# A change to a kernel

A Trainium2 kernel in raw Bass. Each change is traced through the code before it is run; then its result is given, and at the end why.

## The inputs

The reference program's inputs, by name, type and shape:

~~~text
r_dense_features: float32 [2048, 128]
ids: int32 [2048, 26]
tbl_0: float32 [1250, 128]
tbl_1: float32 [12500, 128]
tbl_2: float32 [1250, 128]
tbl_3: float32 [1250, 128]
tbl_4: float32 [125000, 128]
tbl_5: float32 [1250, 128]
tbl_6: float32 [1000, 128]
tbl_7: float32 [1000, 128]
tbl_8: float32 [1250, 128]
tbl_9: float32 [1000, 128]
tbl_10: float32 [12500, 128]
tbl_11: float32 [12500, 128]
tbl_12: float32 [1000, 128]
tbl_13: float32 [1250, 128]
tbl_14: float32 [1000, 128]
tbl_15: float32 [1000, 128]
tbl_16: float32 [1250, 128]
tbl_17: float32 [1000, 128]
tbl_18: float32 [1000, 128]
tbl_19: float32 [1250, 128]
tbl_20: float32 [1000, 128]
tbl_21: float32 [1000, 128]
tbl_22: float32 [12500, 128]
tbl_23: float32 [1250, 128]
tbl_24: float32 [12500, 128]
tbl_25: float32 [12500, 128]
W_top1: float32 [479, 512]
b_top1: float32 [512]
W_top2: float32 [512, 256]
b_top2: float32 [256]
W_top3: float32 [256, 1]
~~~

## The kernel

This version passes the check below. Parts that the changes do not touch are left out, as marked.

~~~python
import concourse.bass as bass
from concourse import mybir
from contextlib import ExitStack
BATCH = 2048
DIM = 128
TABLE_ROWS = [1250, 12500, 1250, 1250, 125000, 1250, 1000, 1000, 1250, 1000, 12500, 12500, 1000,
              1250, 1000, 1000, 1250, 1000, 1000, 1250, 1000, 1000, 12500, 1250, 12500, 12500]
N_TABLES = len(TABLE_ROWS)
FEATURES = N_TABLES + 1
HIDDEN1 = 512
HIDDEN2 = 256
TILE = 128
N_TILES = BATCH // TILE
SLOTS = 2
# ... lines 15 to 21 stand in the diff
N_GATHERED = len(GATHERED_TABLES)
TABLE_ORDER = GATHERED_TABLES + ONEHOT_TABLES
SPLIT = N_GATHERED + 1
OH_ROWS = 8
OH_PARTS = SMALL // OH_ROWS
OH_HALVES = 1
HALF_ROWS = OH_ROWS // OH_HALVES
HALVES = N_ONEHOT * OH_HALVES
ONEHOT_BUFS = 3
EARLY_TABLES = 3
LOAD_PARTS = 112
# ... lines 33 to 48 stand in the diff
          (3, 1, 0), (15, 1, 69), (18, 1, 102),
          (6, 2, 0), (9, 2, 60), (21, 2, 111)]
KT_BLOCKS = [[m for m in BLOCKS if m[1] == kt] for kt in range(PAIR_KT)]
BLOCKS.sort()
KT_ROWS = [127, 126, 126, 128]
BIAS_ROW = 126
KT1 = PAIR_KT + 1
# ... lines 56 to 61 stand in the diff
    place = [0] + [t + 1 for t in TABLE_ORDER]
    i, j = sorted((place[f], place[g + 1]))
    return i * (2 * FEATURES - i - 1) // 2 + j - i - 1
def batch_slot(n):
    slot = n % EMB_SLOTS
    return slot, sum(BATCH_SIZES[k % T_BATCHES] for k in range(slot, n + 1, EMB_SLOTS))
def bank_uses(bank, n):
# ... lines 69 to 75 stand in the diff
    ALU = mybir.AluOpType
    ACT = mybir.ActivationFunctionType
    ids_v = ids.rearrange("(p t) f -> p (t f)", t=N_TILES)
    out_v = out.rearrange("(p t) o -> p (t o)", t=N_TILES)
    ctx = ExitStack()
    with ctx:
        def sb(name, shape, dt=fp32):
            return ctx.enter_context(nc.sbuf_tensor(name, shape, dt))
        def pb(name, shape):
            return ctx.enter_context(nc.psum_tensor(name, shape, fp32))
        def sem(name):
            return ctx.enter_context(nc.semaphore(name))
        def over(name, shape):
            with nc.sbuf_tensor(name + "_raw", shape, fp32) as raw:
                pass
            return raw, sb(name + "_low", shape, fp32r)
        def under(name, shape):
            return ctx2.enter_context(nc.sbuf_tensor(name, shape, fp32))
        ids_all = sb("ids_all", [128, N_TILES, N_GATHERED], i32)
        with nc.sbuf_tensor("ids_by_table", [128, GCOLS], i32) as ids_by_table:
# ... lines 96 to 107 stand in the diff
        row_id = sb("row_id", [128, OH_ROWS])
        x1 = sb("x1", [128, KT1, GCOLS])
        x1_high = sb("x1_high", [128, KT1, GCOLS], fp32r)
        x1_low = sb("x1_low", [128, KT1, GCOLS], fp32r)
        h1_high = sb("h1_high", [128, M1, GCOLS], fp32r)
        h1_low = sb("h1_low", [128, M1, GCOLS], fp32r)
        h2 = sb("h2", [128, M2, GCOLS])
        y = sb("y", [128, N_TILES])
        w1_high = sb("w1_high", [128, KT1, HIDDEN1], fp32r)
        w1_raw, w1_low = over("w1", [128, KT1, HIDDEN1])
        w2_high = sb("w2_high", [128, M1, HIDDEN2], fp32r)
        w2_raw, w2_low = over("w2", [128, M1, HIDDEN2])
        w3_sb = sb("w3_sb", [128, M2])
        b2_sb = sb("b2_sb", [128, M2])
        ident = sb("ident", [128, 128])
        ident_r = sb("ident_r", [128, 128], fp32r)
        onehot = sb("onehot", [128, ONEHOT_BUFS, HALF_ROWS, GCOLS], fp32r)
        ps_t = [pb(f"ps_t{i}", [128, PER_BANK * TILE]) for i in range(2)]
        ps_g = [pb(f"ps_g{i}", [128, CHUNK, 128]) for i in range(2)]
# ... lines 127 to 130 left out
        gathered = [sem(f"gathered{i}") for i in range(EMB_SLOTS)]
        dense_loaded = sem("dense_loaded")
        dense_copied = sem("dense_copied")
# ... lines 134 to 139 left out
        setup_done = sem("setup_done")
        ids_casted = sem("ids_casted")
        table_loaded = [sem(f"table_loaded{i}") for i in range(N_ONEHOT)]
# ... lines 143 to 146 left out
        weights_high_made = sem("weights_high_made")
        weights_low_made = sem("weights_low_made")
        ids_spread = sem("ids_spread")
        onehot_made = sem("onehot_made")
        onehot_used = sem("onehot_used")
        products_copied = sem("products_copied")
        transposed = sem("transposed")
# ... lines 154 to 161 stand in the diff
        h1_high_made = sem("h1_high_made")
        h1_low_made = sem("h1_low_made")
        h2_made = sem("h2_made")
        h2_copied = sem("h2_copied")
        y_made = sem("y_made")
        y_copied = sem("y_copied")
        last_weights_loaded = sem("last_weights_loaded")
        last_x1_packed = [sem(f"last_x1_packed{kt}") for kt in range(PAIR_KT)]
        last_h1_made = sem("last_h1_made")
        last_h1_even = sem("last_h1_even")
        last_h1_odd = sem("last_h1_odd")
        last_h2_made = sem("last_h2_made")
# ... lines 174 to 198 stand in the diff
        last_h2_banks = [ps_g[1][:, m * CHUNK // 2, :] for m in range(M2)]
        last_y = ps_g[0][:, 0, 0:SLOTS]
        table_banks = [ps_g[1][0:OH_PARTS, h * CHUNK // 2:(h + 1) * CHUNK // 2, :].rearrange("p k n -> p (k n)")
                       for h in range(2)]
        table_halves = [slice(h * PER_BANK * TILE, (h + 1) * PER_BANK * TILE) for h in range(2)]
        weights = [(w1.rearrange("(k p) n -> p k n", p=128), w1_raw, w1_high, w1_low),
                   (w2.rearrange("(k p) n -> p k n", p=128), w2_raw, w2_high, w2_low)]
        WEIGHT_PARTS = [(0, k, k + 1) for k in range(KT1)] + [(1, k, k + 2) for k in range(0, M1, 2)]
        def weight_bank(n):
            w, first, last = WEIGHT_PARTS[n]
            return ps_m[n % 2][:, :].rearrange("p (k n) -> p k n", k=last - first)
        block = ctx.enter_context(nc.Block())
        @block.sync
        def _(sp):
            sp.dma_start(ids_all[:, :, :].rearrange("p t f -> p (t f)"), ids_v).then_inc(ids_loaded, 16)
            for i in range(N_ONEHOT):
                src = tables[ONEHOT_TABLES[i]].rearrange("(p k) d -> p (k d)", k=OH_ROWS)
                for p in (slice(0, LOAD_PARTS), slice(LOAD_PARTS, OH_PARTS)):
# ... lines 217 to 253 stand in the diff
        @block.gpsimd
        def _(pool):
            pool.memset(ident[:, :], 0.0).then_inc(ident_ready, 1)
            pool.wait_ge(ident_ready, 1)
            pool.affine_select(out=ident[:, :], in_=ident[:, :], compare_op=ALU.not_equal, fill=1.0,
                               base=0, pattern=[[-1, 128]], channel_multiplier=1).then_inc(ident_ready, 1)
            pool.iota(row_id_int[:, :], pattern=[[1, OH_ROWS]], base=0, channel_multiplier=OH_ROWS)\
                .then_inc(row_ids_made, 1)
            pool.wait_ge(ids_loaded, 16)
            for t in range(N_TILES):
                for i in range(T_BATCHES):
                    n = t * T_BATCHES + i
                    slot, _ = batch_slot(n)
                    if n >= EMB_SLOTS:
                        pool.wait_ge(transposed, n - EMB_SLOTS + 1)
                    for k in range(BATCH_SIZES[i]):
                        f = i * PER_BANK + k
                        pool.indirect_dma_start(
# ... lines 272 to 285 stand in the diff
                row = i * GROUPS + q
                nc.tensor.matmul(ps_m[i % 2][:, 0:GCOLS], ident_r[:, row:row + 1].to_broadcast([128, 128]),
                                 ids_cast[:, :], start=True, stop=True).then_inc(ids_spread, 1)
            def onehot_product(q, i):
                if q == 0:
                    pe.wait_ge(table_high_made, i + 1)
# ... lines 292 to 301 stand in the diff
                    for k in range(HALF_ROWS):
                        r = h * HALF_ROWS + k
                        for part in (table_high, table_low):
                            last = nc.tensor.matmul(
                                onehot_rows(q, i, 1), part[:, i, r * DIM:(r + 1) * DIM],
                                onehot[0:OH_PARTS, half % ONEHOT_BUFS, k, :],
                                start=(r == 0 and part is table_high),
                                stop=(r == OH_ROWS - 1 and part is table_low))
                    last.then_inc(onehot_used, 1)
                if i + 3 < N_ONEHOT:
                    pe.wait_ge(onehot_made, q * HALVES + (i + 2) * OH_HALVES)
                    spread_ids(q, i + 3)
            def transpose_batch(q, b, i):
                n = (SLOTS * q + b) * T_BATCHES + i
                slot, count = batch_slot(n)
                pe.wait_ge(gathered[slot], 16 * count)
                if n >= 2:
                    pe.wait_ge(bank_copied[n % 2], bank_uses(n % 2, n))
                for k in range(BATCH_SIZES[i]):
                    last = nc.tensor.transpose(ps_t[n % 2][:, k * TILE:(k + 1) * TILE], emb[:, slot, k, :], ident[:, :])
                last.then_inc(transposed, 1)
            def products_and_transposes(q):
                for i in range(N_ONEHOT):
                    onehot_product(q, i)
                    for k in batches_after(i):
                        transpose_batch(q, 0, k)
            def features_ready(q, b):
                for bank in range(2):
# ... lines 330 to 355 stand in the diff
                    pe.wait_ge(weights_high_made, len(WEIGHT_PARTS))
                    pe.wait_ge(weights_low_made, len(WEIGHT_PARTS))
            def layer1(u, m):
                if m == 1 and u > 0:
                    pe.wait_ge(y_copied, u)
                if m >= 2:
                    pe.wait_ge(h1_low_made, M1 * u + m - 1)
                for kt in range(KT1):
                    n = KT_ROWS[kt]
                    w = slice(m * 128, (m + 1) * 128)
                    last = split_products(h_bank(m), w1_high[0:n, kt, w], w1_low[0:n, kt, w],
                                          x1_high[0:n, kt, :], x1_low[0:n, kt, :], kt == 0, kt == KT1 - 1)
                last.then_inc(h1_made, 1)
            def layer2(u):
                def products(m, kts):
                    w = slice(m * 128, (m + 1) * 128)
                    for kt in kts:
                        last = split_products(h_bank(m), w2_high[:, kt, w], w2_low[:, kt, w],
                                              h1_high[:, kt, :], h1_low[:, kt, :], kt == 0, kt == M1 - 1)
                    return last
# ... lines 376 to 381 left out
            def layer3(u):
# ... lines 383 to 385 left out
                for b in range(SLOTS):
                    for kt in range(M2):
                        last = nc.tensor.matmul(ps_y[:, b:b + 1], h2[:, kt, tile_cols(b)], w3_sb[:, kt:kt + 1],
                                                start=(kt == 0), stop=(kt == M2 - 1))
                last.then_inc(y_made, 1)
            def last_layer1(b, kts):
                for kt in kts:
                    if kt < PAIR_KT and b == 1:
                        pe.wait_ge(last_x1_packed[kt], 16 * len(KT_BLOCKS[kt]))
                    n = KT_ROWS[kt]
                    for m in range(M1):
                        last = nc.tensor.matmul(last_h1_banks[m], w1_last[0:n, kt, m * 128:(m + 1) * 128],
                                                x1[0:n, kt, tile_cols(b)], start=(kt == PAIR_KT), stop=(kt == PAIR_KT - 1))
                        if kt == PAIR_KT - 1:
                            last.then_inc(last_h1_made, 1)
            def last_layer2(b):
                for kt in range(M1):
                    if b == 0:
                        pe.wait_ge(last_h1_odd, kt + 1)
                    elif kt % 2 == 0:
# ... lines 406 to 408 left out
                    for m in range(M2):
                        last = nc.tensor.matmul(last_h2_banks[m], w2_last[:, kt, m * 128:(m + 1) * 128],
                                                h1_last[:, kt, tile_cols(b)], start=(kt == 0), stop=(kt == M1 - 1))
                        if kt == M1 - 1:
                            last.then_inc(last_h2_made, 1)
            def last_layer3(b):
                pe.wait_ge(last_h2_even, b + 1)
                pe.wait_ge(last_h2_odd, b + 1)
                for kt in range(M2):
                    last = nc.tensor.matmul(last_y[:, b:b + 1], h2[:, kt, tile_cols(b)], w3_sb[:, kt:kt + 1],
                                            start=(kt == 0), stop=(kt == M2 - 1))
                return last
            def first_tile(q):
                products_and_transposes(q)
                if q > 1:
                    layer3(q - 2)
                transpose_batch(q, 1, 0)
                features_ready(q, 0)
                for c in range(CHUNKS):
# ... lines 428 to 434 stand in the diff
            pe.wait_ge(onehot_made, OH_HALVES)
            spread_ids(0, 2)
            for q in range(LAST):
                first_tile(q)
                if q > 0:
                    x1_ready(q - 1)
                for m in range(M1):
                    if q > 0:
                        layer1(q - 1, m)
                    if 2 + m < T_BATCHES:
# ... lines 445 to 448 left out
                for c in range(CHUNKS):
                    gram_chunk(q, 1, c)
# ... lines 451 to 457 left out
                    if c == 2:
                        pe.wait_ge(onehot_made, (q + 1) * HALVES + OH_HALVES)
                        spread_ids(q + 1, 2)
            first_tile(LAST)
            x1_ready(LAST - 1)
            for m in range(M1):
                layer1(LAST - 1, m)
                if m == 1:
                    transpose_batch(LAST, 1, 2)
            layer2(LAST - 1)
            transpose_batch(LAST, 1, 3)
# ... lines 469 to 475 stand in the diff
            last_layer1(0, [PAIR_KT] + list(range(PAIR_KT)))
            pe.wait_ge(last_h1_odd, M1)
# ... lines 478 to 486 stand in the diff
            last_layer1(1, range(PAIR_KT))
            last_layer2(1)
            last_layer3(1).then_inc(y_made, 1)
        @block.vector
        def _(dve):
            def make_half(q, i, h):
                half = q * HALVES + i * OH_HALVES + h
                dve.wait_ge(ids_spread, N_ONEHOT * q + i + 1)
                if half >= ONEHOT_BUFS:
                    dve.wait_ge(onehot_used, half - ONEHOT_BUFS + 1)
                shape = [128, HALF_ROWS, GCOLS]
                rows = row_id[:, h * HALF_ROWS:(h + 1) * HALF_ROWS]
                nc.vector.tensor_tensor(
                    onehot[:, half % ONEHOT_BUFS, :, :], ps_m[i % 2][:, 0:GCOLS].unsqueeze(1).to_broadcast(shape),
                    rows.unsqueeze(2).to_broadcast(shape), ALU.is_equal).then_inc(onehot_made, 1)
            def make_halves(q, first, last):
                for n in range(first, last):
# ... lines 504 to 522 stand in the diff
                nc.vector.tensor_sub(x1_low[:, PAIR_KT, :], x1[:, PAIR_KT, :],
                                     x1_high[:, PAIR_KT, :].bitcast(fp32)).then_inc(dense_low, 1)
            def split_h1(u, m):
                dve.wait_ge(h1_high_made, M1 * u + m + 1)
                nc.vector.scalar_tensor_tensor(
                    h1_low[:, m, :], h_bank(m), 0.0, h1_high[:, m, :].bitcast(fp32),
                    op0=ALU.max, op1=ALU.subtract).then_inc(h1_low_made, 1)
            def split_weights(n):
                w, first, last = WEIGHT_PARTS[n]
                dve.wait_ge(weights_high_made, n + 1)
                _, _, high, low = weights[w]
                k = slice(first, last)
                nc.vector.tensor_sub(low[:, k, :], weight_bank(n), high[:, k, :].bitcast(fp32))\
# ... lines 536 to 542 stand in the diff
            dve.wait_ge(ids_by_table_loaded, 16)
            nc.vector.tensor_copy(ids_cast[:, :], ids_by_table[:, :]).then_inc(ids_casted, 1)
            dve.wait_ge(row_ids_cast, 1)
            make_halves(0, 0, OH_HALVES)
            for i in range(N_ONEHOT):
                for h, part in enumerate(table_halves):
                    dve.wait_ge(table_in_bank[h], i + 1)
                    nc.vector.tensor_sub(table_low[:, i, part], table_banks[h],
                                         table_high[:, i, part].bitcast(fp32)).then_inc(table_low_made, 1)
                if i + 1 < N_ONEHOT:
                    make_halves(0, (i + 1) * OH_HALVES, (i + 2) * OH_HALVES)
# ... lines 554 to 565 stand in the diff
                if q == 0:
                    split_weights(0)
                for m in range(M1):
                    if q > 0:
                        split_h1(q - 1, m)
                    if 2 + m < T_BATCHES:
                        copy_transposes(q, 2 + m)
                    if q == 0:
                        split_weights(m + 1)
# ... lines 575 to 587 stand in the diff
                    copy_transposes(LAST, 2)
            def last_relu1(b, m):
                dve.wait_ge(last_h1_made, b * M1 + m + 1)
                nc.vector.tensor_scalar(h1_last[:, m, tile_cols(b)], last_h1_banks[m], 0.0, None, op0=ALU.max)\
                    .then_inc(last_h1_odd, 1)
            copy_transposes(LAST, 3)
            for m in range(M1):
# ... lines 595 to 601 stand in the diff
                    for m in range(1, M1, 2):
                        last_relu1(b, m)
                dve.wait_ge(last_h2_made, b * M2 + 2)
                nc.vector.tensor_scalar(h2[:, 1, tile_cols(b)], last_h2_banks[1], b2_sb[:, 1:2], 0.0,
                                        op0=ALU.add, op1=ALU.max).then_inc(last_h2_odd, 1)
        @block.scalar
        def _(act):
            act.dma_start(ids_by_table[:, :], ids_t).then_inc(ids_by_table_loaded, 16)
            act.dma_start(x1[:, PAIR_KT, :], dense_t[:, 0:GCOLS]).then_inc(dense_loaded, 16)
            with nc.allow_non_contiguous_dma(reason="512 values, once"):
                act.dma_start(b2_sb[:, :], b2.rearrange("(m p) -> p m", p=128)).then_inc(vectors_loaded, 16)
                act.dma_start(w3_sb[:, :], w3.rearrange("(m p) o -> p (m o)", p=128)).then_inc(vectors_loaded, 16)
            def split_table(i):
                act.wait_ge(table_loaded[i], 32)
                nc.scalar.activation(table_high[:, i, :], table_raw[:, i, :], ACT.Copy)\
                    .then_inc(table_high_made, 1)
                for h, part in enumerate(table_halves):
                    if i > 0:
                        act.wait_ge(table_low_made, 2 * (i - 1) + h + 1)
                    nc.scalar.activation(table_banks[h], table_raw[:, i, part], ACT.Copy)\
                        .then_inc(table_in_bank[h], 1)
# ... lines 623 to 660 stand in the diff
            def relu1(u):
                for m in range(M1):
                    act.wait_ge(h1_made, M1 * u + m + 1)
                    nc.scalar.activation(h1_high[:, m, :], h_bank(m), ACT.Relu).then_inc(h1_high_made, 1)
            def relu2(u):
                for m in range(M2):
                    act.wait_ge(h2_made, M2 * u + m + 1)
                    nc.scalar.activation(h2[:, m, :], h_bank(m), ACT.Relu, bias=b2_sb[:, m:m + 1])\
                        .then_inc(h2_copied, 1)
            def copy_scores(u):
                act.wait_ge(y_made, u + 1)
                nc.scalar.activation(y[:, SLOTS * u:SLOTS * (u + 1)], ps_y, ACT.Copy).then_inc(y_copied, 1)
            def split_weights(n):
                w, first, last = WEIGHT_PARTS[n]
                act.wait_ge(weights_loaded[w], 16)
                _, raw, high, _ = weights[w]
                k = slice(first, last)
                if n < 2:
                    act.wait_ge(onehot_made, HALVES)
                else:
                    act.wait_ge(weights_low_made, n - 1)
                nc.scalar.activation(weight_bank(n), raw[:, k, :], ACT.Copy)
                nc.scalar.activation(high[:, k, :], raw[:, k, :], ACT.Copy)\
                    .then_inc(weights_high_made, 1)
# ... lines 685 to 696 stand in the diff
                if q == 0:
                    for n in range(len(WEIGHT_PARTS)):
                        split_weights(n)
                else:
                    relu1(q - 1)
                split_dense()
                if q == 1:
                    act.wait_ge(vectors_loaded, 32)
                if q > 0:
                    relu2(q - 1)
                for c in range(CHUNKS):
                    copy_gram(q, 1, c)
# ... lines 709 to 723 stand in the diff
                    nc.scalar.activation(h1_last[:, m, tile_cols(b)], last_h1_banks[m], ACT.Relu)\
                        .then_inc(last_h1_even, 1)
                act.wait_ge(last_h2_made, b * M2 + 1)
                nc.scalar.activation(h2[:, 0, tile_cols(b)], last_h2_banks[0], ACT.Relu, bias=b2_sb[:, 0:1])\
                    .then_inc(last_h2_even, 1)
            act.wait_ge(y_made, GROUPS)
            nc.scalar.activation(y[:, SLOTS * LAST:], last_y, ACT.Copy).then_inc(y_copied, 1)
def w1_rows(a, b1, np):
    rows = np.zeros((KT1, 128, HIDDEN1), a.dtype)
    for f0, kt, row in BLOCKS:
        n, g = block_size(f0)
        for f in range(f0, f0 + n):
            for k in range(f, PAIR_G):
                rows[kt, row + (f - f0) * g + k - f0] = a[pair_row(f, k)]
    rows[0, BIAS_ROW] = b1
    rows[PAIR_KT] = a[FEATURES * (FEATURES - 1) // 2:]
    return rows.reshape(KT1 * 128, HIDDEN1)
def kernel(**inputs):
    import numpy as _np
    import concourse.bacc as _bacc
    from concourse import mybir as _mybir
    from concourse.bass_utils import run_bass_kernel_spmd as _run
# ... lines 746 to 752 stand in the diff
    arrays, args = {}, {}
    for name in names:
        a = inputs[name]
        if name == "ids":
            a = a[:, GATHERED_TABLES]
        if name == "W_top1":
            a = w1_rows(_np.asarray(a), _np.asarray(inputs["b_top1"]), _np)
        a = _np.ascontiguousarray(a)
# ... lines 761 to 767 stand in the diff
~~~

## The check

Each version is built for the chip and then run in the instruction-level simulator with its race detector on. The run must end, and the outputs must be finite and agree with the reference within bounds. A version can fail by a data race, a semaphore race, a deadlock, NaN or inf, wrong values, a read of memory that it has not written, or a refusal by the build. The simulator fills memory that was never written with NaN and refuses most reads of bytes that still belong to an earlier tile.

## Change 1, to the kernel above

~~~diff
--- before.py
+++ after.py
@@ -15,7 +15,7 @@
 GROUPS = N_TILES // SLOTS
 GCOLS = SLOTS * TILE
 LAST = GROUPS - 1
-N_ONEHOT = 8
+N_ONEHOT = 9
 SMALL = min(TABLE_ROWS)
 ONEHOT_TABLES = [f for f in range(N_TABLES) if TABLE_ROWS[f] == SMALL][:N_ONEHOT]
 GATHERED_TABLES = [f for f in range(N_TABLES) if f not in ONEHOT_TABLES]
@@ -33,16 +33,17 @@
 PER_BANK = 512 // TILE
 BATCH_SIZES = [min(PER_BANK, N_GATHERED - i) for i in range(0, N_GATHERED, PER_BANK)]
 T_BATCHES = len(BATCH_SIZES)
-EMB_SLOTS = 6
-ROWS = 32
-PACK = 128 // ROWS
+EMB_SLOTS = 8
+PACK = 4
 GMM = TILE // PACK
 CHUNK = 8
 CHUNKS = GMM // CHUNK
 PAIR_G = FEATURES - 1
+GRAM_M = PACK * PAIR_G
+ROWS = 32
+LAST_M = (PACK - 1) * ROWS + PAIR_G
 PER_GRAM = CHUNK * 128 // GCOLS
-GRAM_M = (PACK - 1) * ROWS + PAIR_G
-DVE_CLASS = PACK - 1
+COPIES = -(-N_ONEHOT // 2)
 BLOCK = 3
 PAIR_KT = 3
 BLOCKS = [(0, 0, 0), (12, 0, 78), (24, 0, 120),
@@ -56,6 +57,8 @@
 M1 = HIDDEN1 // 128
 M2 = HIDDEN2 // 128
 N_MOVES = len(BLOCKS)
+STORES = [(0, 12), (12, PAIR_G - 12)]
+N_STORES = PACK * len(STORES)
 def block_size(f):
     return min(BLOCK, PAIR_G - f), PAIR_G - f
 def pair_row(f, g):
@@ -69,7 +72,7 @@
     return len(range(bank, n, 2))
 def batches_after(i):
     return [k for k in range(T_BATCHES) if max(0, N_ONEHOT - 1 - T_BATCHES + k) == i]
-def build(nc, dense_t, ids, ids_t, tables, w1, w2, b2, w3, out):
+def build(nc, dense_t, ids, ids_t, tables, w1, w2, b2, w3, scratch, out):
     fp32 = mybir.dt.float32
     fp32r = mybir.dt.float32r
     i32 = mybir.dt.int32
@@ -96,12 +99,15 @@
             pass
         ids_cast = sb("ids_cast", [128, GCOLS], fp32r)
         emb = sb("emb", [128, EMB_SLOTS, PER_BANK, DIM])
-        featT = sb("featT", [128, SLOTS, TILE, ROWS])
-        gram = sb("gram", [PAIR_G, PAIR_G, GCOLS])
+        featT = sb("featT", [128, SLOTS * GMM, FEATURES, PACK])
+        gram_all = sb("gram", [GRAM_M, PACK * PAIR_G * GMM])
+        gram = gram_all[:, :].rearrange("p (j g k) -> p j g k", j=PACK, g=PAIR_G)
+        last_gram = gram_all[0:PAIR_G, :].rearrange("f (g s) -> f g s", g=PAIR_G)
         with ExitStack() as ctx2:
             w1_last = under("w1_last", [128, KT1, HIDDEN1])
             w2_last = under("w2_last", [128, M1, HIDDEN2])
             h1_last = under("h1_last", [128, M1, GCOLS])
+            feat_last = under("feat_last", [128, TILE, ROWS])
         table_high = sb("table_high", [OH_PARTS, N_ONEHOT, OH_ROWS * DIM], fp32r)
         table_raw, table_low = over("table", [OH_PARTS, N_ONEHOT, OH_ROWS * DIM])
         row_id_int = sb("row_id_int", [128, OH_ROWS], i32)
@@ -154,8 +160,10 @@
         bank_copied = [sem(f"bank_copied{i}") for i in range(2)]
         gram_made = sem("gram_made")
         gram_copied = sem("gram_copied")
-        gram_copied_too = sem("gram_copied_too")
-        x1_packed = [sem(f"x1_packed{b}") for b in range(SLOTS)]
+        last_gram_copied = [sem(f"last_gram_copied{i}") for i in range(2)]
+        last_features_made = sem("last_features_made")
+        gram_stored = [sem(f"gram_stored{b}") for b in range(SLOTS)]
+        x1_packed = sem("x1_packed")
         x1_high_made = sem("x1_high_made")
         x1_low_made = sem("x1_low_made")
         h1_made = sem("h1_made")
@@ -174,25 +182,35 @@
         last_h2_even = sem("last_h2_even")
         last_h2_odd = sem("last_h2_odd")
         out_stored = sem("out_stored")
-        def features(f, n):
-            return featT[:, :, :, f:f + n].rearrange("d b s f -> d f b s")
+        def features(f, n, b=None):
+            packs = slice(0, SLOTS * GMM) if b is None else slice(b * GMM, (b + 1) * GMM)
+            return featT[:, packs, f:f + n, :].rearrange("d m f j -> d f m j")
+        def last_features(f, n):
+            return feat_last[:, :, f:f + n].rearrange("d s f -> d f s")
         def onehot_rows(q, i, n):
             at = i % PER_GRAM * GCOLS
-            buffer = ps_g[0 if q == 0 else i // PER_GRAM]
+            buffer = ps_g[0 if q == 0 else i // PER_GRAM % 2]
             return buffer[:, :, :].rearrange("p k n -> p (k n)")[:, at:at + n * GCOLS]
-        def transposed_batch(b, i, n):
+        def transposed_batch(q, b, i):
+            n = (SLOTS * q + b) * T_BATCHES + i
             k = BATCH_SIZES[i]
-            src = ps_t[n % 2][:, 0:k * TILE].rearrange("d (f s) -> d f s", f=k)
-            return src, features(1 + i * PER_BANK, k)[:, :, b, :]
+            src = ps_t[n % 2][:, 0:k * TILE]
+            if (q, b) == (LAST, 1):
+                return last_features(1 + i * PER_BANK, k), src.rearrange("d (f s) -> d f s", f=k)
+            return features(1 + i * PER_BANK, k, b), src.rearrange("d (f m j) -> d f m j", f=k, j=PACK)
         def tile_cols(b):
             return slice(b * TILE, (b + 1) * TILE)
-        def gram_copy(q, b, c, s):
-            cols = gram[:, :, b * TILE + c * CHUNK * PACK:b * TILE + (c + 1) * CHUNK * PACK]
-            cols = cols.rearrange("f g (k s) -> f s k g", s=PACK)
-            src = ps_g[(b * CHUNKS + c) % 2][s * ROWS:s * ROWS + PAIR_G, :, s * PAIR_G:(s + 1) * PAIR_G]
-            return cols[:, s, :, :], src
-        def dve_classes(q, b):
-            return (2, 3) if (q, b) == (LAST, 1) else (DVE_CLASS,)
+        def gram_copy(b, c):
+            n = b * CHUNKS + c
+            src = ps_g[n % 2][0:GRAM_M, :, 0:GRAM_M].rearrange("p k (g j) -> p j g k", j=PACK)
+            return gram[:, :, :, c * CHUNK:(c + 1) * CHUNK], src
+        def last_gram_copy(c, s):
+            at = s * GMM + c * CHUNK
+            src = ps_g[c % 2][s * ROWS:s * ROWS + PAIR_G, :, s * PAIR_G:(s + 1) * PAIR_G]
+            return last_gram[:, :, at:at + CHUNK], src.rearrange("f k g -> f g k")
+        def last_block(f, kt, row):
+            n, g = block_size(f)
+            return x1[row:row + n * g, kt, tile_cols(1)], last_gram[f:f + n, f:PAIR_G, :]
         def h_bank(m):
             return ps_m[m % 2][:, 0:GCOLS]
         last_h1_banks = [ps[:, 0:TILE] for ps in ps_m + ps_t]
@@ -217,37 +235,45 @@
                     sp.dma_start(table_raw[p, i, :], src[p, :]).then_inc(table_loaded[i], 16)
             for n, (src, raw, _, _) in enumerate(weights):
                 sp.dma_start(raw[:, :, :], src).then_inc(weights_loaded[n], 16)
-            def pack_x1(q, b):
+            def store_gram(q, b):
+                sp.wait_ge(gram_copied, CHUNKS * (SLOTS * q + b + 1))
+                if q > 1:
+                    sp.wait_ge(x1_packed, 16 * N_MOVES * (q - 1))
+                for j in range(PACK):
+                    for f, n in STORES:
+                        sp.dma_start(scratch[q % 2, f:f + n, f:PAIR_G, b * TILE + j * GMM:b * TILE + (j + 1) * GMM],
+                                     gram[f * PACK + j:(f + n - 1) * PACK + j + 1:PACK, j, f:PAIR_G, :])\
+                            .then_inc(gram_stored[b], 16)
+            def pack_x1(q, tiles):
                 if q > 0:
-                    sp.wait_ge(x1_high_made, SLOTS * (q - 1) + b + 1)
-                    sp.wait_ge(x1_low_made, SLOTS * (q - 1) + b + 1)
-                sp.wait_ge(gram_copied, CHUNKS * (SLOTS * q + b + 1))
-                sp.wait_ge(gram_copied_too, CHUNKS * (SLOTS * q + b + 1))
+                    sp.wait_ge(x1_high_made, q)
+                    sp.wait_ge(x1_low_made, q)
+                for b in range(tiles):
+                    sp.wait_ge(gram_stored[b], 16 * N_STORES * (q + 1))
                 for f, kt, row in BLOCKS:
                     n, g = block_size(f)
-                    sp.dma_start(x1[row:row + n * g, kt, tile_cols(b)], gram[f:f + n, f:PAIR_G, tile_cols(b)])\
-                        .then_inc(x1_packed[b], 16)
+                    cols = slice(0, tiles * TILE)
+                    sp.dma_start(x1[row:row + n * g, kt, cols], scratch[q % 2, f:f + n, f:PAIR_G, cols])\
+                        .then_inc(x1_packed, 16)
             def load_dense(q):
                 sp.wait_ge(dense_copied, q)
                 sp.wait_ge(dense_high, q)
                 sp.wait_ge(dense_low, q)
                 sp.dma_start(x1[:, PAIR_KT, :], dense_t[:, q * GCOLS:(q + 1) * GCOLS]).then_inc(dense_loaded, 16)
             for q in range(LAST):
-                pack_x1(q, 0)
+                store_gram(q, 0)
                 load_dense(q + 1)
-                pack_x1(q, 1)
+                store_gram(q, 1)
+                pack_x1(q, SLOTS)
             sp.wait_ge(onehot_used, HALVES * GROUPS)
             sp.dma_start(w1_last[:, :, :], weights[0][0]).then_inc(last_weights_loaded, 16)
             sp.dma_start(w2_last[:, :, :], weights[1][0]).then_inc(last_weights_loaded, 16)
-            pack_x1(LAST, 0)
-            sp.wait_ge(x1_high_made, SLOTS * LAST)
-            sp.wait_ge(x1_low_made, SLOTS * LAST)
-            sp.wait_ge(gram_copied, SLOTS * CHUNKS * GROUPS)
-            sp.wait_ge(gram_copied_too, SLOTS * CHUNKS * GROUPS)
-            for f, kt, row in KT_BLOCKS[0]:
-                n, g = block_size(f)
-                sp.dma_start(x1[row:row + n * g, kt, tile_cols(1)], gram[f:f + n, f:PAIR_G, tile_cols(1)])\
-                    .then_inc(last_x1_packed[kt], 16)
+            store_gram(LAST, 0)
+            pack_x1(LAST, 1)
+            sp.wait_ge(last_gram_copied[0], CHUNKS)
+            sp.wait_ge(last_gram_copied[1], CHUNKS)
+            for move in KT_BLOCKS[0]:
+                sp.dma_start(*last_block(*move)).then_inc(last_x1_packed[0], 16)
             sp.wait_ge(y_copied, GROUPS)
             sp.dma_start(out_v, y[:, :]).then_inc(out_stored, 16)
             sp.wait_ge(out_stored, 16)
@@ -272,14 +298,12 @@
                             out=emb[:, slot, k, :], out_offset=None, in_=tables[GATHERED_TABLES[f]][:, :],
                             in_offset=bass.IndirectOffsetOnAxis(ap=ids_all[:, t, f:f + 1], axis=0),
                         ).then_inc(gathered[slot], 16)
-            pool.wait_ge(x1_high_made, SLOTS * LAST)
-            pool.wait_ge(x1_low_made, SLOTS * LAST)
-            pool.wait_ge(gram_copied, SLOTS * CHUNKS * GROUPS)
-            pool.wait_ge(gram_copied_too, SLOTS * CHUNKS * GROUPS)
-            for f, kt, row in KT_BLOCKS[2]:
-                n, g = block_size(f)
-                pool.dma_start(x1[row:row + n * g, kt, tile_cols(1)], gram[f:f + n, f:PAIR_G, tile_cols(1)])\
-                    .then_inc(last_x1_packed[kt], 16)
+            pool.wait_ge(x1_high_made, LAST)
+            pool.wait_ge(x1_low_made, LAST)
+            pool.wait_ge(last_gram_copied[0], CHUNKS)
+            pool.wait_ge(last_gram_copied[1], CHUNKS)
+            for move in KT_BLOCKS[2]:
+                pool.dma_start(*last_block(*move)).then_inc(last_x1_packed[2], 16)
         @block.tensor
         def _(pe):
             def spread_ids(q, i):
@@ -292,10 +316,10 @@
                     pe.wait_ge(table_low_made, 2 * (i + 1))
                     if i >= PER_GRAM:
                         pe.wait_ge(products_copied, (i - PER_GRAM) // 2 + 1)
-                elif i in (0, N_ONEHOT // 2):
-                    chunks = CHUNKS * SLOTS * q - (1 if i == 0 else 0)
-                    pe.wait_ge(gram_copied, chunks)
-                    pe.wait_ge(gram_copied_too, chunks)
+                elif i in (0, PER_GRAM):
+                    pe.wait_ge(gram_copied, CHUNKS * SLOTS * q - (1 if i == 0 else 0))
+                elif i == 2 * PER_GRAM:
+                    pe.wait_ge(products_copied, COPIES * q + 1)
                 for h in range(OH_HALVES):
                     half = q * HALVES + i * OH_HALVES + h
                     pe.wait_ge(onehot_made, half + 1)
@@ -330,26 +354,38 @@
                     pe.wait_ge(bank_copied[bank], bank_uses(bank, (SLOTS * q + b + 1) * T_BATCHES))
                 if b == 0:
                     pe.wait_ge(dense_copied, q + 1)
-                    pe.wait_ge(products_copied, N_ONEHOT // 2 * (q + 1))
+                    pe.wait_ge(products_copied, COPIES * (q + 1))
+                elif q == LAST:
+                    pe.wait_ge(last_features_made, 3)
             def gram_chunk(q, b, c):
                 n = b * CHUNKS + c
                 if n >= 2:
                     pe.wait_ge(gram_copied, SLOTS * CHUNKS * q + n - 1)
-                    pe.wait_ge(gram_copied_too, SLOTS * CHUNKS * q + n - 1)
+                for k in range(CHUNK):
+                    m = b * GMM + c * CHUNK + k
+                    last = nc.tensor.matmul(ps_g[n % 2][0:GRAM_M, k, 0:GRAM_M],
+                                            featT[:, m, 0:PAIR_G, :].rearrange("d f j -> d (f j)"),
+                                            featT[:, m, 1:FEATURES, :], start=True, stop=True)
+                last.then_inc(gram_made, 1)
+            def last_gram_chunk(c):
+                if c >= 2:
+                    pe.wait_ge(last_gram_copied[0], c - 1)
+                    pe.wait_ge(last_gram_copied[1], c - 1)
+                else:
+                    pe.wait_ge(gram_copied, SLOTS * CHUNKS * LAST + CHUNKS + c - 1)
                 for k in range(CHUNK):
                     s = (c * CHUNK + k) * PACK
-                    last = nc.tensor.matmul(
-                        ps_g[n % 2][0:GRAM_M, k, 0:PACK * PAIR_G],
-                        featT[:, b, s:s + PACK, :].rearrange("d s f -> d (s f)")[:, 0:GRAM_M],
-                        featT[:, b, s:s + PACK, 1:FEATURES], start=True, stop=True)
+                    rows = feat_last[:, s:s + PACK, :].rearrange("d s f -> d (s f)")[:, 0:LAST_M]
+                    last = nc.tensor.matmul(ps_g[c % 2][0:LAST_M, k, 0:GRAM_M], rows,
+                                            feat_last[:, s:s + PACK, 1:FEATURES], start=True, stop=True)
                 last.then_inc(gram_made, 1)
             def split_products(out, w_high, w_low, x_high, x_low, first, final):
                 nc.tensor.matmul(out, w_high, x_high, start=first, stop=False)
                 nc.tensor.matmul(out, w_high, x_low, start=False, stop=False)
                 return nc.tensor.matmul(out, w_low, x_high, start=False, stop=final)
             def x1_ready(u):
-                pe.wait_ge(x1_high_made, SLOTS * (u + 1))
-                pe.wait_ge(x1_low_made, SLOTS * (u + 1))
+                pe.wait_ge(x1_high_made, u + 1)
+                pe.wait_ge(x1_low_made, u + 1)
                 pe.wait_ge(dense_high, u + 1)
                 pe.wait_ge(dense_low, u + 1)
                 if u == 0:
@@ -428,7 +464,7 @@
                     gram_chunk(q, 0, c)
                 transpose_batch(q, 1, 1)
             pe.wait_ge(ids_casted, 1)
-            pe.wait_ge(setup_done, 3)
+            pe.wait_ge(setup_done, 2)
             for i in range(2):
                 spread_ids(0, i)
             pe.wait_ge(row_ids_cast, 1)
@@ -469,7 +505,7 @@
             layer3(LAST - 1)
             pe.wait_ge(last_weights_loaded, 32)
             pe.wait_ge(dense_loaded, 16 * GROUPS)
-            pe.wait_ge(x1_packed[0], 16 * N_MOVES * GROUPS)
+            pe.wait_ge(x1_packed, 16 * N_MOVES * GROUPS)
             pe.wait_ge(y_copied, LAST)
             for bank in range(2):
                 pe.wait_ge(bank_copied[bank], bank_uses(bank, N_TILES * T_BATCHES - 1))
@@ -478,9 +514,9 @@
             transpose_batch(LAST, 1, 4)
             features_ready(LAST, 1)
             for c in range(CHUNKS):
-                gram_chunk(LAST, 1, c)
-            pe.wait_ge(gram_copied, SLOTS * CHUNKS * GROUPS)
-            pe.wait_ge(gram_copied_too, SLOTS * CHUNKS * GROUPS)
+                last_gram_chunk(c)
+            pe.wait_ge(last_gram_copied[0], CHUNKS)
+            pe.wait_ge(last_gram_copied[1], CHUNKS)
             last_layer2(0)
             last_layer1(1, [PAIR_KT])
             last_layer3(0)
@@ -504,19 +540,18 @@
                     make_half(q, n // OH_HALVES, n % OH_HALVES)
             def copy_transposes(q, i):
                 n = (SLOTS * q + 1) * T_BATCHES + i
-                src, dst = transposed_batch(1, i, n)
                 dve.wait_ge(transposed, n + 1)
-                nc.vector.tensor_copy(dst, src).then_inc(bank_copied[n % 2], 1)
-            def copy_gram(q, b, c):
-                dve.wait_ge(gram_made, CHUNKS * (SLOTS * q + b) + c + 1)
-                if q > 0 and c == 0:
-                    dve.wait_ge(x1_packed[b], 16 * N_MOVES * q)
-                for s in dve_classes(q, b):
-                    last = nc.vector.tensor_copy(*gram_copy(q, b, c, s))
-                last.then_inc(gram_copied_too, 1)
-            def split_x1(q, b):
-                dve.wait_ge(x1_high_made, SLOTS * q + b + 1)
-                at = slice(0, 128), slice(0, PAIR_KT), tile_cols(b)
+                nc.vector.tensor_copy(*transposed_batch(q, 1, i)).then_inc(bank_copied[n % 2], 1)
+            def copy_last_gram(c):
+                dve.wait_ge(gram_made, SLOTS * CHUNKS * LAST + CHUNKS + c + 1)
+                if c == 0:
+                    dve.wait_ge(gram_stored[0], 16 * N_STORES * GROUPS)
+                for s in range(PACK // 2, PACK):
+                    last = nc.vector.tensor_copy(*last_gram_copy(c, s))
+                last.then_inc(last_gram_copied[1], 1)
+            def split_x1(q):
+                dve.wait_ge(x1_high_made, q + 1)
+                at = slice(0, 128), slice(0, PAIR_KT)
                 nc.vector.tensor_sub(x1_low[at], x1[at], x1_high[at].bitcast(fp32)).then_inc(x1_low_made, 1)
             def split_dense(q):
                 dve.wait_ge(dense_high, q + 1)
@@ -536,7 +571,6 @@
                     .then_inc(weights_low_made, 1)
             dve.wait_ge(row_ids_made, 1)
             nc.vector.tensor_copy(row_id[:, :], row_id_int[:, :]).then_inc(row_ids_cast, 1)
-            nc.vector.memset(featT[:, :, :, FEATURES:ROWS], 0.0).then_inc(setup_done, 1)
             nc.vector.memset(x1[96:128, 0:PAIR_KT, :], 1.0).then_inc(setup_done, 1)
             dve.wait_ge(ident_ready, 2)
             nc.vector.tensor_copy(ident_r[:, :], ident[:, :]).then_inc(setup_done, 1)
@@ -554,12 +588,12 @@
             for q in range(GROUPS):
                 if q > 0:
                     make_halves(q, ONEHOT_BUFS, HALVES)
-                    split_x1(q - 1, 0)
+                if q == LAST:
+                    dve.wait_ge(onehot_used, HALVES * GROUPS)
+                    nc.vector.memset(feat_last[:, :, FEATURES:ROWS], 0.0).then_inc(last_features_made, 1)
                 copy_transposes(q, 0)
-                for c in range(CHUNKS):
-                    if q > 0 and c == 2:
-                        split_x1(q - 1, 1)
-                    copy_gram(q, 0, c)
+                if q > 0:
+                    split_x1(q - 1)
                 copy_transposes(q, 1)
                 if q == LAST:
                     continue
@@ -575,13 +609,7 @@
                 if q == 0:
                     split_weights(M1 + 1)
                 split_dense(q)
-                copy_gram(q, 1, 0)
-                make_halves(q + 1, 0, 1)
-                copy_gram(q, 1, 1)
-                copy_gram(q, 1, 2)
-                make_halves(q + 1, 1, 2)
-                copy_gram(q, 1, 3)
-                make_halves(q + 1, 2, ONEHOT_BUFS)
+                make_halves(q + 1, 0, ONEHOT_BUFS)
             for m in range(M1):
                 split_h1(LAST - 1, m)
                 if m == 1:
@@ -595,7 +623,7 @@
                 last_relu1(0, m)
             copy_transposes(LAST, 4)
             for c in range(CHUNKS):
-                copy_gram(LAST, 1, c)
+                copy_last_gram(c)
             dve.wait_ge(vectors_loaded, 32)
             for b in range(SLOTS):
                 if b == 1:
@@ -623,38 +651,44 @@
             for i in range(EARLY_TABLES):
                 split_table(i)
             def copy_products(q, j):
-                act.wait_ge(onehot_used, HALVES * q + 2 * OH_HALVES * (j + 1))
+                n = min(2, N_ONEHOT - 2 * j)
+                act.wait_ge(onehot_used, HALVES * q + OH_HALVES * (2 * j + n))
                 nc.scalar.activation(
-                    features(SPLIT + 2 * j, 2),
-                    onehot_rows(q, 2 * j, 2).rearrange("d (f b s) -> d f b s", f=2, b=SLOTS),
+                    features(SPLIT + 2 * j, n),
+                    onehot_rows(q, 2 * j, n).rearrange("d (f m j) -> d f m j", f=n, j=PACK),
                     ACT.Copy).then_inc(products_copied, 1)
             def copy_transposes(q, i):
                 n = SLOTS * q * T_BATCHES + i
-                src, dst = transposed_batch(0, i, n)
                 act.wait_ge(transposed, n + 1)
-                nc.scalar.activation(dst, src, ACT.Copy).then_inc(bank_copied[n % 2], 1)
+                nc.scalar.activation(*transposed_batch(q, 0, i), ACT.Copy).then_inc(bank_copied[n % 2], 1)
             def copy_first_half(q):
                 act.wait_ge(dense_loaded, 16 * (q + 1))
-                nc.scalar.activation(featT[:, :, :, 0], x1[:, PAIR_KT, :].rearrange("d (b s) -> d b s", b=SLOTS),
+                nc.scalar.activation(featT[:, :, 0, :].rearrange("d (b k) j -> d b k j", b=SLOTS),
+                                     x1[:, PAIR_KT, :].rearrange("d (b j k) -> d b k j", b=SLOTS, j=PACK),
                                      ACT.Copy).then_inc(dense_copied, 1)
                 for i in range(N_ONEHOT):
                     if q == 0 and EARLY_TABLES + i < N_ONEHOT:
                         split_table(EARLY_TABLES + i)
-                    if i % 2 == 1:
+                    if i % 2 == 1 or i == N_ONEHOT - 1:
                         copy_products(q, i // 2)
                     for k in batches_after(i):
                         copy_transposes(q, k)
             def copy_gram(q, b, c):
                 act.wait_ge(gram_made, CHUNKS * (SLOTS * q + b) + c + 1)
-                if q > 0 and c == 0:
-                    act.wait_ge(x1_packed[b], 16 * N_MOVES * q)
-                for s in [s for s in range(PACK) if s not in dve_classes(q, b)]:
-                    dst, src = gram_copy(q, b, c, s)
-                    last = nc.scalar.activation(dst, src, ACT.Copy)
-                last.then_inc(gram_copied, 1)
-            def split_x1(q, b):
-                act.wait_ge(x1_packed[b], 16 * N_MOVES * (q + 1))
-                at = slice(0, 128), slice(0, PAIR_KT), tile_cols(b)
+                if c == 0 and (q, b) != (0, 0):
+                    act.wait_ge(gram_stored[1 - b], 16 * N_STORES * (q + b))
+                dst, src = gram_copy(b, c)
+                nc.scalar.activation(dst, src, ACT.Copy).then_inc(gram_copied, 1)
+            def copy_last_gram(c):
+                act.wait_ge(gram_made, SLOTS * CHUNKS * LAST + CHUNKS + c + 1)
+                if c == 0:
+                    act.wait_ge(gram_stored[0], 16 * N_STORES * GROUPS)
+                for s in range(PACK // 2):
+                    last = nc.scalar.activation(*last_gram_copy(c, s), ACT.Copy)
+                last.then_inc(last_gram_copied[0], 1)
+            def split_x1(q):
+                act.wait_ge(x1_packed, 16 * N_MOVES * (q + 1))
+                at = slice(0, 128), slice(0, PAIR_KT)
                 nc.scalar.activation(x1_high[at], x1[at], ACT.Copy).then_inc(x1_high_made, 1)
             def split_dense():
                 nc.scalar.activation(x1_high[:, PAIR_KT, :], x1[:, PAIR_KT, :], ACT.Copy).then_inc(dense_high, 1)
@@ -685,12 +719,10 @@
             for q in range(GROUPS):
                 copy_first_half(q)
                 if q > 0:
-                    split_x1(q - 1, 0)
+                    split_x1(q - 1)
                 if q > 1:
                     copy_scores(q - 2)
                 for c in range(CHUNKS):
-                    if q > 0 and c == 2:
-                        split_x1(q - 1, 1)
                     copy_gram(q, 0, c)
                 if q == LAST:
                     continue
@@ -709,15 +741,19 @@
             relu1(LAST - 1)
             relu2(LAST - 1)
             copy_scores(LAST - 1)
+            act.wait_ge(onehot_used, HALVES * GROUPS)
+            act.wait_ge(dense_copied, GROUPS)
+            act.wait_ge(products_copied, COPIES * GROUPS)
+            for f, n in ((0, 1), (SPLIT, N_ONEHOT)):
+                nc.scalar.activation(last_features(f, n).rearrange("d f (m j) -> d f m j", j=PACK), features(f, n, 1),
+                                     ACT.Copy).then_inc(last_features_made, 1)
             for c in range(CHUNKS):
-                copy_gram(LAST, 1, c)
-            act.wait_ge(x1_low_made, SLOTS * LAST)
-            act.wait_ge(gram_copied, SLOTS * CHUNKS * GROUPS)
-            act.wait_ge(gram_copied_too, SLOTS * CHUNKS * GROUPS)
-            for f, kt, row in KT_BLOCKS[1]:
-                n, g = block_size(f)
-                act.dma_start(x1[row:row + n * g, kt, tile_cols(1)], gram[f:f + n, f:PAIR_G, tile_cols(1)])\
-                    .then_inc(last_x1_packed[kt], 16)
+                copy_last_gram(c)
+            act.wait_ge(x1_low_made, LAST)
+            act.wait_ge(last_gram_copied[0], CHUNKS)
+            act.wait_ge(last_gram_copied[1], CHUNKS)
+            for move in KT_BLOCKS[1]:
+                act.dma_start(*last_block(*move)).then_inc(last_x1_packed[1], 16)
             for b in range(SLOTS):
                 for m in range(0, M1, 2) if b == 1 else []:
                     act.wait_ge(last_h1_made, b * M1 + m + 1)
@@ -746,7 +782,9 @@
     nc = _bacc.Bacc("TRN2", target_bir_lowering=False, num_devices=1)
     by_tile = _np.asarray(inputs["r_dense_features"]).reshape(TILE, N_TILES, DIM).transpose(2, 1, 0)
     inputs["dense_t"] = by_tile.reshape(DIM, BATCH)
-    by_table = _np.asarray(inputs["ids"]).reshape(TILE, GROUPS, SLOTS, N_TABLES).transpose(3, 1, 2, 0)
+    in_packs = _np.arange(TILE).reshape(PACK, GMM).T.reshape(TILE)
+    inputs["ids"] = _np.asarray(inputs["ids"]).reshape(TILE, N_TILES, N_TABLES)[in_packs].reshape(BATCH, N_TABLES)
+    by_table = inputs["ids"].reshape(TILE, GROUPS, SLOTS, N_TABLES).transpose(3, 1, 2, 0)
     inputs["ids_t"] = by_table[(ONEHOT_TABLES + GATHERED_TABLES)[:128 // GROUPS]].reshape(128, GCOLS)
     names = ["dense_t", "ids", "ids_t"] + [f"tbl_{f}" for f in range(N_TABLES)]
     names += ["W_top1", "W_top2", "b_top2", "W_top3"]
@@ -761,7 +799,8 @@
         arrays[f"in_{name}_dram"] = a
         args[name] = nc.dram_tensor(f"in_{name}_dram", a.shape, _mybir.dt.from_np(a.dtype), kind="ExternalInput").ap()
     out = nc.dram_tensor("out_0_dram", (BATCH, 1), _mybir.dt.float32, kind="ExternalOutput").ap()
+    scratch = nc.dram_tensor("gram_dram", (2, PAIR_G, PAIR_G, GCOLS), _mybir.dt.float32, kind="Internal").ap()
     build(nc, args["dense_t"], args["ids"], args["ids_t"], [args[f"tbl_{f}"] for f in range(N_TABLES)],
-          args["W_top1"], args["W_top2"], args["b_top2"], args["W_top3"], out)
+          args["W_top1"], args["W_top2"], args["b_top2"], args["W_top3"], scratch, out)
     r = _run(nc, [arrays], core_ids=[0])
     return r.results[0]["out_0_dram"]
~~~

### Trace

1. Hunks in order.
- `N_ONEHOT` 8→9: `N_GATHERED` 17, `BATCH_SIZES` [4,4,4,4,1], `HALVES` 9.
- `EMB_SLOTS` 8, `GRAM_M` 104, `LAST_M` 122, `COPIES` 5. `STORES` is (0,12),(12,14), so `N_STORES` is 8.
- `featT` becomes [128,64,27,4]. `gram` becomes [104,3328] with two views. `feat_last` joins the `under` tensors.
- Semaphores: `gram_copied_too` goes. `gram_stored`, `last_gram_copied` and `last_features_made` come, and `x1_packed` is single.
- Helpers for features, product rows and gram copies are rewritten.
- SP: gram goes through DRAM `scratch`, then to `x1`. The last tile moves directly.
- Pool and ACT: last moves are re-guarded.
- PE: new waits, `gram_chunk`, `last_gram_chunk`, `setup_done` 2.
- DVE: gram copies removed except in the last tile; whole `split_x1`; new memset.
- ACT: all gram copies but DVE's in the last tile, odd product copy, `last_features` copies.
- Host: ids permuted, scratch tensor.

2. Space. Five tensors change most. Before: emb 12288 + featT 32768 + gram 26624 + tables 65536 = 137216 bytes. After: 16384 + 27648 + 13312 + 73728 = 131072. The total shrinks. The overlay is 8192+4096+4096+16384 = 32768, inside `table_high` at 36864, so it does not reach `table_low`.

3. Do sample orders agree? `in_packs[k*4+j] = j*32+k`, so gathered row 4m+j holds sample 32j+m. `transposed_batch` splits columns as `(f m j)` into `features`. One-hot columns use the same permuted ids. Dense is unpermuted but read as `"d (b j k) -> d b k j"`, giving sample 32j+k at pack k. The store writes scratch column `b*TILE + j*GMM + m`, natural order. Output `y` is natural too, and `out_v` is unchanged.

4. Gram indexing. Output partition is 4f+j', column 4g+j. `gram_copy` gives `[p,j,g,k]` on both sides. The store takes partitions `f*PACK + j` in steps of 4 with the same `j`, so only same-sample products leave. For (12,14) the stop is 100+j+1 ≤ 104. Shapes are [14,14,32] on both sides. The partition step is in dim 0, the place the Trainium skill's DMA page says the DGE takes partitions from. Each block has f0 a multiple of 3. Blocks below 12 lie in the first store; those from 12 on need g ≥ 12, which the second covers.

5. Last tile. `feat_last[:, s:s+PACK]` gives partitions 32s+f and columns 26s+g. The copy puts k at `s*GMM + c*CHUNK + k`, sample 32s+8c+k, matching step 3. Columns 27..31 of the stationary rows come from the DVE memset, 1..17 from `copy_transposes`, 0 and 18..26 from ACT. `pe.wait_ge(last_features_made, 3)` equals the total of 1+2, so no subset can meet it.

6. Does `feat_last` overwrite live `table_high`? DVE and ACT both wait `onehot_used` ≥ 72, the last product. Can DVE's wait stall PE? `make_halves(LAST,3,9)` precedes it. Product 8 additionally needs `products_copied` 36, an ACT copy needing products 0 and 1 only. The tile-0 transposes with k=0..4 after i=3..7 are copied by ACT. No cycle.

7. Product rows in PSUM. For q=0, table 8 reuses offset 0 of `ps_g[0]` and waits `(8-4)//2+1` = 3, the copy of tables 4 and 5 that held that offset. For q>0, i=0 waits 8q-1 gram copies, so chunk 6 is out of `ps_g[0]`; i=4 waits 8q, freeing `ps_g[1]`; i=8 waits 5q+1, freeing tables 0 and 1 of this group. The final copy has n=min(2,1)=1 and waits 9q+9. `features_ready` waits 5(q+1) before gram writes. All closed.

8. Startup with nine tables. ACT at i=5 does `split_table(8)`, needing table 7's subtraction. DVE makes half 7 first, needing `onehot_used` 5. Product 4 needs `products_copied` 1, issued at ACT i=1. PE product 6 needs copy 2, issued at ACT i=3; product 8 needs copy 3, at ACT i=5. The transpose after product 5 needs batch 0 copied, at ACT i=3. It progresses.

9. DVE lost its `gram_made` wait. Can `copy_transposes(q,0)` overwrite `featT` tile 1 while `gram_chunk(q-1,1,3)` reads? It waits `transposed` for a transpose issued on PE after those grams. The Trainium skill's TensorE page says matmuls start and complete in program order. ACT's dense write for q follows its own `copy_gram(q-1,1,3)`, which waited `gram_made`. Closed.

10. Gram buffer reuse. ACT at (q,1,0) waits `gram_stored[0]` 128(q+1); at (q,0,0) waits `gram_stored[1]` 128q. For q=3: 512 and 384. SP's `store_gram(3,0)` waits `gram_copied` 28, exactly both tiles of q=0..2 plus four chunks. Could stores of the next group fill an earlier count? `pack_x1` on SP waits both full counts before the next store, so no.

11. Scratch reuse. For q=2, `x1_packed` ≥ 144 guards half 0 after pack 0. Pack 1 has already been issued, so could its increments make up 144? `pack_x1(1)` waited `x1_high_made` 1, and ACT makes that only after `x1_packed` 144. Count already complete. Moves read scratch after `gram_stored`, the completion count the DMA page asks for.

12. Cycle over SP, ACT and DVE. ACT q: first half, `split_x1(q-1)`, grams tile 0, relu, dense, grams tile 1. SP: store(q,0), load dense (needs the `dense_low` DVE makes before its next halves), store(q,1), pack. `dense_loaded` for q+1 arrives before ACT needs it. DVE's `split_x1(q-1)` waits only ACT's high half. Old x1_high readers are done because `relu1(q-2)` waited `h1_made`. The q+1 `spread_ids` lines at c=0 are left out; the printed gram chunks no longer depend on DVE, so no printed line closes a loop.

13. Tail. `last_gram_chunk(0)` waits 56+4-1 = 59 (tile 0 chunk 2 copied), c=1 waits 60, and c=2,3 wait both engines' counts of 1 and 2. ACT reads quadrants 0,1 and DVE 2,3 of one bank; the PSUM page allows different quadrants. Both wait `gram_stored[0]` 1024 before overwriting the gram bytes. PE's `x1_packed` 1152 = 144·8 is reached, with `pack_x1(LAST,1)` needing only tile 0. Last moves wait both copies and `x1_low_made` 7.

14. Other points. `setup_done` 2 matches the two remaining increments. Gram copies have three free dims each, from PSUM on ACT, legal. The gram output of 104 columns at stride 128 stays inside a bank. With parity changed, table 8 uses `ps_m[0]`; product 8 waits its `onehot_made` before `layer1` writes that bank. ids row 8·8+7 = 71 is below 128.

15. Weighing. No fault was found. The riskiest access is the `featT` tile 1 overwrite by DVE without a gram wait, closed by `dve.wait_ge(transposed, n + 1)` and PE order. Next is the strided-partition store, closed by its dim-0 step. Residual doubt is in left-out lines and builder handling of the stepped slice. The forecast is a pass.

Verdict before the run: it passes the check (chance of passing: 87 in 100).

### Result

The version passed the check.

## Why change 1 passed

A near version failed with a semaphore race:

~~~text
SemaphoreRace: DVE (I-4838) increments semaphore 146:last_gram_copied from 2 to 3 and is not ordered after PE (I-4318)'s wait for it >= 2, which can be met by Activation (I-5374) (incremented it to 1) and also by this update: on hardware the wait may pass after either.
~~~

From that version to this one (the hunks that bear on the fault; 4 others are left out):

~~~diff
--- before.py
+++ after.py
@@ -161,5 +161,5 @@
         gram_made = sem("gram_made")
         gram_copied = sem("gram_copied")
-        last_gram_copied = sem("last_gram_copied")
+        last_gram_copied = [sem(f"last_gram_copied{i}") for i in range(2)]
         last_features_made = sem("last_features_made")
         gram_stored = [sem(f"gram_stored{b}") for b in range(SLOTS)]
@@ -368,5 +370,6 @@
             def last_gram_chunk(c):
                 if c >= 2:
-                    pe.wait_ge(last_gram_copied, 2 * (c - 1))
+                    pe.wait_ge(last_gram_copied[0], c - 1)
+                    pe.wait_ge(last_gram_copied[1], c - 1)
                 else:
                     pe.wait_ge(gram_copied, SLOTS * CHUNKS * LAST + CHUNKS + c - 1)
@@ -545,5 +549,5 @@
                 for s in range(PACK // 2, PACK):
                     last = nc.vector.tensor_copy(*last_gram_copy(c, s))
-                last.then_inc(last_gram_copied, 1)
+                last.then_inc(last_gram_copied[1], 1)
             def split_x1(q):
                 dve.wait_ge(x1_high_made, q + 1)
@@ -682,5 +686,5 @@
                 for s in range(PACK // 2):
                     last = nc.scalar.activation(*last_gram_copy(c, s), ACT.Copy)
-                last.then_inc(last_gram_copied, 1)
+                last.then_inc(last_gram_copied[0], 1)
             def split_x1(q):
                 act.wait_ge(x1_packed, 16 * N_MOVES * (q + 1))
~~~

The easiest place to break is the last tile, where ACT and DVE each copy half of every gram chunk and PE refills the same two buffers. PE's `last_gram_chunk(2)` writes `ps_g[0]` again, so both readers of chunk 0 must be done. The lines that secure this are `pe.wait_ge(last_gram_copied[0], c - 1)` and `pe.wait_ge(last_gram_copied[1], c - 1)`: one semaphore is raised only by ACT, the other only by DVE, each in its own order.

The near version had one `last_gram_copied`, raised by both, and PE waited for `2 * (c - 1)`, which is 2 at c = 2. DVE's second copy waits only for `gram_made` of chunk 1, which PE issues before that wait. So 2 can mean one copy by each engine or two by DVE, with ACT still reading chunk 0. The message says this: the wait for >= 2 can be met by Activation's update and also by DVE's; of the printed waits on it, only the one at c = 2 asks for 2. The near version's later waits on it are not printed; a wait for all eight increments would not be ambiguous.

On a chip the early PE write could meet ACT's read in one bank and quadrant, which the Trainium skill's PSUM page calls a collision (not run).

The trace in hindsight. The forecast was right. Step 13 decides it: "c=2,3 wait both engines' counts of 1 and 2", with ACT on quadrants 0 and 1 and DVE on 2 and 3. It records the two counters but does not say that one summed counter would let DVE stand in for ACT, and step 15 ranks the `featT` overwrite as riskier. A statement in step 12 is false: "the printed gram chunks no longer depend on DVE". `gram_chunk(q, 1, 3)` stands behind the printed `pe.wait_ge(onehot_made, (q + 1) * HALVES + OH_HALVES)` at c == 2, which DVE raises, and `features_ready` waits for DVE's `bank_copied`. Of `gram_chunk`'s own waits, the diff removed only the one for DVE's gram copies. The conclusion stands, because DVE reaches `make_halves(q + 1, 0, ONEHOT_BUFS)` without waiting for any gram chunk of tile 1. The counts of 1152, 59 and 60, 128 per store round, 36 and 72 hold on recount. Step 12 rests partly on left-out `spread_ids` lines. The pass settles, for the simulator, the doubts of step 15 about the left-out lines and the builder's handling of the stepped partition slice.

To carry over. When two engines share the evacuation of a PSUM buffer that a third refills, check whether an intermediate wait on their common counter can be met by one engine running ahead. If it can, give each engine its own semaphore, or wait only for the full total.
